# A change to a kernel

A Trainium2 kernel in Tile. Each change is traced through the code before it is run; then its result is given, and at the end why.

## The inputs

From the reference program:

~~~python
kernel_name = 'mk_conv_preact_d2_conv_nchw768_ffd36f'
def setup_inputs(seed: int = 0):
    np.random.seed(seed)
    _w = jnp.asarray
    def _rec_inputs():
        import jax
        import jax.numpy as jnp
        _gk = jax.random.key(seed)
        x = -0.0001538 + 1 * jax.random.normal(jax.random.fold_in(_gk, 1), (8, 768, 32, 32), jnp.float32)
        return x
    x = _rec_inputs()
    def _L0_conv_setup():
        import jax, jax.numpy as jnp
        import numpy as np
        NUM_HEADS = 12
        key = jax.random.key(seed)
        k1, k2, k3 = jax.random.split(key, 3)
        B, C, H, W = (8, 768, 32, 32)
        x = jax.random.normal(k1, (B, C, H, W), dtype=jnp.float32)
        W_qkv = jax.random.normal(k2, (3 * C, C), dtype=jnp.float32) * C ** (-0.5)
        W_proj = jax.random.normal(k3, (C, C), dtype=jnp.float32) * C ** (-0.5)
        b_proj = jnp.zeros((C,), dtype=jnp.float32)
        return {'x': x, 'W_qkv': W_qkv, 'W_proj': W_proj, 'b_proj': b_proj}
    _L0_conv_all = _L0_conv_setup()
    _L0_conv_in = {k: v for k, v in _L0_conv_all.items() if k in ('W_qkv', 'W_proj', 'b_proj', )}
    del _L0_conv_all
    def _L1_conv_setup():
        import jax, jax.numpy as jnp
        import numpy as np
        K = 7
        PAD = K // 2
        EPS = 1e-12
        def _offsets():
            offs = []
            offs += [(i, i) for i in range(K)]
            offs += [(i, K // 2) for i in range(K)]
            offs += [(i, K - 1 - i) for i in range(K)]
            offs += [(K // 2, i) for i in range(K)]
            return offs
        key = jax.random.key(seed)
        k1, k2, k3 = jax.random.split(key, 3)
        B, C, H, W = (8, 768, 64, 64)
        OUT_C = 768
        feature = jax.random.normal(k1, (B, C, H, W), dtype=jnp.float32)
        conv_w = jax.random.normal(k2, (OUT_C, C + 4 * K), dtype=jnp.float32) * 0.02
        conv_b = jax.random.normal(k3, (OUT_C,), dtype=jnp.float32) * 0.02
        return {'feature': feature, 'conv_w': conv_w, 'conv_b': conv_b}
    _L1_conv_all = _L1_conv_setup()
    _L1_conv_in = {k: v for k, v in _L1_conv_all.items() if k in ('conv_w', 'conv_b', )}
    del _L1_conv_all
    return {
        "x": x,
        "L0_conv_W_qkv": _L0_conv_in["W_qkv"],
        "L0_conv_W_proj": _L0_conv_in["W_proj"],
        "L0_conv_b_proj": _L0_conv_in["b_proj"],
        "L1_conv_conv_w": _L1_conv_in["conv_w"],
        "L1_conv_conv_b": _L1_conv_in["conv_b"],
    }
~~~

## The kernel

This version passes the check below.

~~~python
import concourse.bass as bass
import concourse.tile as tile
from concourse import bass_isa, mybir
from concourse._compat import with_exitstack
from concourse.masks import make_identity
F32 = mybir.dt.float32
AF = mybir.ActivationFunctionType
ALU = mybir.AluOpType
AX = mybir.AxisListType
PSUM = bass.MemoryType.PSUM
DRAM = bass.MemoryType.DRAM
P = 128
NB, C, H, W = 8, 768, 32, 32
N = H * W
J = C // P
NH, HD = 12, 64
HP = NH // 2
MT = N // P
HF = N // 2
GN_EPS = 1e-5
NORM_EPS2 = 1e-24
STEP = (33, 32, 31, 1)
PAD = 99
WIN = P + PAD
ROW = PAD + N + PAD
NCORR = 28
NROW = 14
HH = NH // 2
STEPS = 4
AHEAD, LAG = 3, 4
TAIL = 13.0
EXP, SUM, STEP_US = 1.08, 1.28, 1.92
def windows(ap, *dims):
    return bass.AP(tensor=ap.tensor, offset=ap.offset, ap=[list(d) for d in dims])
class Clock:
    def __init__(self):
        self.now, self.count, self.jobs = 0.0, 0, []
        self.act, self.rows, self.poll = 0.0, ([], []), lambda: None
    def after(self, us, job):
        self.count += 1
        self.jobs.append((self.now + us, self.count, job))
    def act_work(self, us, may, job, row=0):
        self.rows[row].append((us, may, job))
    def feed_act(self):
        while self.act <= self.now + 1.0:
            self.poll()
            firsts = [(row, row[0][1]()) for row in self.rows if row]
            can = [(max(at - self.act, 0.0) > 0.3, n) for n, (_, at) in enumerate(firsts) if at is not None]
            if not can:
                return
            row, at = firsts[min(can)[1]]
            us, _, job = row.pop(0)
            self.act = max(self.act, at, self.now - 2.0) + us
            job()
    def pass_time(self, us):
        until = self.now + us
        while True:
            self.feed_act()
            due = min(self.jobs, key=lambda j: j[:2], default=None)
            if due is None or due[0] > until:
                break
            self.jobs.remove(due)
            self.now = max(self.now, due[0])
            due[2]()
        self.now = until
        self.feed_act()
    def settle(self):
        while self.jobs:
            self.pass_time(1.0)
@with_exitstack
def two_layers(ctx, tc, x, wkv, wproj, bproj, wconv, wcorr, bconv, out):
    nc = tc.nc
    def pool(name, bufs, **kw):
        return ctx.enter_context(tc.tile_pool(name=name, bufs=bufs, **kw))
    const = pool("const", 1)
    xnpool = pool("xnpool", 1)
    x1pool = pool("x1pool", 1)
    fpool = pool("fpool", 1)
    vopool = pool("vopool", HP)
    o0pool = pool("o0pool", 1)
    wpool = pool("wpool", 2)
    bcpool = pool("bcpool", 4)
    bkpool = pool("bkpool", 2)
    expool = pool("expool", 2 * AHEAD)
    rdpool = pool("rdpool", 1)
    junkpool = pool("junkpool", 1)
    wk = pool("wk", 3)
    uvpool = pool("uvpool", 1)
    st = pool("st", 1)
    mm = pool("mm", 3, space=PSUM)
    avp = pool("avp", 2, space=PSUM)
    smp = pool("smp", 1, space=PSUM)
    dpool = pool("dpool", 4, space=DRAM)
    dconst = pool("dconst", 1, space=DRAM)
    ctx.enter_context(tc.manual_schedule())
    clock = Clock()
    later = clock
    ready = set()
    def work(shape, name):
        return wk.tile(shape, F32, tag="wk", name=name)
    def psum(shape, name):
        return mm.tile(shape, F32, tag="mm", name=name)
    def small(name):
        return smp.tile([P, 512], F32, tag="sm", name=name)
    xv = x.rearrange("b (p j) n -> b p j n", j=J)
    ov = out.rearrange("b (p j) n -> b p j n", j=J)
    def load(pl, tag, b):
        t = pl.tile([P, J, N], F32, tag=tag, name=f"{tag}{b}")
        for j in range(J):
            nc.sync.dma_start(out=t[:, j, :], in_=xv[b, :, j, :])
        return t
    kinds = {"k": wkv[:, :, 0:C], "v": wkv[:, :, C : 2 * C], "p": wproj, "c": wconv}
    uses = ["k", "v"]
    for b in range(NB + 1):
        uses += ["c"] * (b > 0) + ["k"] * (b + 1 < NB) + ["p"] * (b < NB) + ["v"] * (b + 1 < NB)
    loaded = []
    def load_weights(engine=None):
        if len(loaded) < len(uses):
            kind = uses[len(loaded)]
            w = wpool.tile([P, J * C], F32, tag="w", name=f"w{kind}{len(loaded)}")
            src = kinds[kind]
            if kind in "kv":
                w3 = w.rearrange("p (j c) -> p j c", j=J)
                for j in range(J):
                    (engine or nc.sync).dma_start(out=w3[:, j, :], in_=src[:, j, :])
            else:
                nc.sync.dma_start(out=w.rearrange("p (a i m) -> p a i m", a=J, i=J), in_=src)
            loaded.append((kind, w))
    used = []
    def weights(kind):
        used.append(kind)
        at, w = loaded[len(used) - 1]
        assert at == kind
        return w.rearrange("p (j c) -> p j c", j=J) if kind in "kv" else w.rearrange("p (a i m) -> p a i m", a=J, i=J)
    xn = load(xnpool, "xn", 0)
    load_weights(nc.scalar)
    load_weights(nc.scalar)
    ident = const.tile([P, P], F32, name="ident")
    make_identity(nc, ident)
    group = const.tile([P, P // 4, 4], F32, name="group")
    nc.gpsimd.memset(group, 0.25)
    for base, sign in ((0, 1), (3, -1)):
        nc.gpsimd.affine_select(
            out=group, in_=group, compare_op=ALU.is_ge, fill=0.0, base=base,
            pattern=[[-4 * sign, P // 4], [0, 4]], channel_multiplier=sign,
        )
    group_m = group.rearrange("p g r -> p (g r)")
    mask = const.tile([P, 4, 3], F32, name="mask")
    nc.gpsimd.memset(mask, 1.0)
    for q in range(0, P, W):
        for line, base, cm in ((0, W - 2, -1), (2, -1, 1), (3, W - 2, -1)):
            nc.gpsimd.affine_select(
                out=mask[q : q + W, line, :], in_=mask[q : q + W, line, :], compare_op=ALU.is_ge,
                fill=0.0, base=base, pattern=[[-1, 3]], channel_multiplier=cm,
            )
    mask_m = mask.rearrange("p l j -> p (l j)")
    neghalf = const.tile([P, 4], F32, name="neghalf")
    nc.gpsimd.memset(neghalf, -0.5)
    wcorr_sb = const.tile([P, J, P], F32, name="wcorr_sb")
    nc.gpsimd.memset(wcorr_sb, 0.0)
    cs = const.tile([P, 2, HF], F32, name="cs")
    nc.gpsimd.memset(cs, 0.0)
    bproj_sb = const.tile([P, J], F32, name="bproj_sb")
    bconv_sb = const.tile([P, J], F32, name="bconv_sb")
    nc.sync.dma_start(out=bproj_sb, in_=bproj)
    nc.sync.dma_start(out=bconv_sb, in_=bconv)
    nc.sync.dma_start(out=wcorr_sb[0:NCORR, :, :], in_=wcorr)
    rows = [dconst.tile([NROW, ROW], F32, name=f"rows{i}") for i in range(2)]
    zero = work([NROW, PAD], "zero")
    nc.vector.memset(zero, 0.0)
    for r in rows:
        nc.sync.dma_start(out=r[:, 0:PAD], in_=zero)
        nc.sync.dma_start(out=r[:, PAD + N : ROW], in_=zero)
    def gn_tile(name):
        return st.tile([P, 2 * J, 6], F32, tag="bn", bufs=2, name=name)
    def gn_stats(bn, t, j, hf):
        nc.vector.bn_stats(out=bn[:, 2 * j + hf, :], in_=t[:, j, hf * HF : (hf + 1) * HF])
    class Norm:
        def __init__(self, bn, name):
            self.name = name
            self.mv = st.tile([P, 2], F32, tag="mv", bufs=2, name=f"mv{name}")
            nc.vector.bn_aggr(out=self.mv, in_=bn)
        def means(self):
            name, mv = self.name, self.mv
            pm = small(f"pm{name}")
            nc.tensor.matmul(pm[:, 0:1], lhsT=group_m, rhs=mv[:, 0:1], start=True, stop=True)
            self.mean = st.tile([P, 1], F32, tag="mean", bufs=2, name=f"mean{name}")
            nc.vector.tensor_copy(self.mean, pm[:, 0:1])
            d = st.tile([P, 1], F32, tag="d", name=f"d{name}")
            nc.vector.tensor_tensor(d, mv[:, 0:1], self.mean, ALU.subtract)
            self.e = st.tile([P, 1], F32, tag="e", bufs=2, name=f"e{name}")
            nc.vector.scalar_tensor_tensor(self.e, d, d, mv[:, 1:2], ALU.mult, ALU.add)
        def spreads(self):
            name = self.name
            pv = small(f"pv{name}")
            nc.tensor.matmul(pv[:, 0:1], lhsT=group_m, rhs=self.e, start=True, stop=True)
            ve = st.tile([P, 1], F32, tag="ve", name=f"ve{name}")
            nc.vector.tensor_scalar(ve, pv[:, 0:1], GN_EPS, None, ALU.add)
            self.rstd = st.tile([P, 1], F32, tag="rstd", bufs=2, name=f"rstd{name}")
            nc.gpsimd.tensor_tensor(self.rstd, ve, neghalf[:, 0:1], ALU.pow)
        def apply(self, to, src):
            for j in range(J):
                nc.vector.tensor_scalar(to[:, j, :], src[:, j, :], self.mean, self.rstd, ALU.subtract, ALU.mult)
    def first_norm(b, xn, wait):
        bn = gn_tile(f"bn1_{b}")
        for j in range(J):
            for hf in range(2):
                gn_stats(bn, xn, j, hf)
        norm = Norm(bn, f"a{b}")
        later.after(wait, norm.means)
        later.after(wait + 4.0, norm.spreads)
        def apply():
            norm.apply(xn, xn)
            ready.add(("xn", b))
        later.after(wait + 6.0, apply)
    def head_m2(bn, m2, name):
        d = st.tile([P, MT * HH], F32, tag="hd", name=f"hd{name}")
        s = st.tile([P, MT * HH], F32, tag="hs", name=f"hs{name}")
        nc.vector.tensor_tensor(d, bn[:, :, 1], bn[:, :, 4], ALU.subtract)
        nc.vector.tensor_tensor(s, bn[:, :, 2], bn[:, :, 5], ALU.add)
        nc.vector.tensor_tensor(d, d, d, ALU.mult)
        nc.vector.scalar_tensor_tensor(m2.rearrange("p t h -> p (t h)"), d, float(HD // 4), s, ALU.mult, ALU.add)
    def to_rows(cols, dr, name):
        pt = small(f"pt{name}")
        nc.tensor.transpose(pt[0 : MT * HH, 0:P], cols.rearrange("p t h -> p (t h)"), ident)
        rs = work([MT * HH, P], f"rs{name}")
        nc.vector.tensor_copy(rs, pt[0 : MT * HH, 0:P])
        for t in range(MT):
            nc.sync.dma_start(out=dr[:, t * P : (t + 1) * P], in_=rs[t * HH : (t + 1) * HH, :])
    class Layer0:
        def __init__(self, b, xn, kind):
            self.b, self.xn, self.kind = b, xn, kind
            self.m2, self.dr = [], []
        def group(self, half, t):
            b, kind = self.b, self.kind
            name = f"{kind}{b}_{half}_{t}"
            if half == 0 and t == 0:
                self.w = weights(kind)
            if t == 0:
                self.bn = st.tile([P, MT * HH, 6], F32, tag="hbn", name=f"{kind}bn{b}_{half}")
            ps = psum([P, 384], name)
            for j in range(J):
                nc.tensor.matmul(
                    ps, lhsT=self.xn[:, j, t * P : (t + 1) * P], rhs=self.w[:, j, half * 384 : half * 384 + 384],
                    start=j == 0, stop=j == J - 1,
                )
            self.keep(ps, half, t)
            for h in range(HH):
                nc.vector.bn_stats(out=self.bn[:, t * HH + h, :], in_=ps[:, h * HD : (h + 1) * HD])
            if t == MT - 1:
                m2 = st.tile([P, MT, HH], F32, tag=f"{kind}m2", bufs=4 if kind == "v" else 2, name=f"m2{name}")
                head_m2(self.bn, m2, name)
                self.m2.append(m2)
                self.dr.append(dpool.tile([HH, N], F32, tag=f"{kind}dr", name=f"dr{name}"))
                self.spread(half)
                if half == 1:
                    load_weights()
        def to_dram(self, cols, half):
            to_rows(cols, self.dr[half], f"{self.kind}{self.b}_{half}")
            ready.add((self.kind, self.b, half))
    class Keys(Layer0):
        def __init__(self, b, xn):
            super().__init__(b, xn, "k")
            self.nk = []
        def keep(self, ps, half, t):
            pass
        def spread(self, half):
            b, m2 = self.b, self.m2[half]
            top = st.tile([P, HH], F32, tag="top", name=f"top{b}_{half}")
            nc.vector.tensor_reduce(top, m2.rearrange("p t h -> p h t"), AX.X, ALU.max)
            most = st.tile([P, HH], F32, tag="most", name=f"most{b}_{half}")
            nc.gpsimd.partition_all_reduce(most, top, P, bass_isa.ReduceOp.max)
            nk = st.tile([P, MT, HH], F32, tag="nk", bufs=4, name=f"nk{b}_{half}")
            self.nk.append(nk)
            def scaled():
                for t in range(MT):
                    nc.vector.tensor_tensor(nk[:, t, :], m2[:, t, :], most, ALU.subtract)
                nc.vector.tensor_scalar(nk, nk, HD ** -0.5 / (HD - 1) ** 2, None, ALU.mult)
                later.after(5.0, lambda: self.to_dram(nk, half))
            later.after(2.0, scaled)
    class Values(Layer0):
        def __init__(self, b, xn):
            super().__init__(b, xn, "v")
            self.vt = [vopool.tile([P, MT, 2, HD], F32, tag="vo", name=f"v{b}_{hp}") for hp in range(HP)]
        def keep(self, ps, half, t):
            for i in range(3):
                to = self.vt[3 * half + i][:, t, :, :]
                at = ps[:, i * P : (i + 1) * P].rearrange("p (e d) -> p e d", e=2)
                if half == 0:
                    nc.scalar.copy(to, at)
                else:
                    nc.vector.tensor_copy(to, at)
        def spread(self, half):
            later.after(5.0, lambda: self.to_dram(self.m2[half], half))
    class Pair:
        def __init__(self, b, hp, keys, values, ot):
            half = hp // 3
            self.b, self.hp, self.half, self.vt, self.ot = b, hp, half, values.vt[hp], ot
            self.keys, self.values = keys, values
            self.rows_at = {}
            self.over, self.spread_at = False, None
            self.exs = {}
            self.passes = {"e": 0, "s": 0}
        def heads(self):
            return [(e, 2 * self.hp + e - HH * self.half) for e in range(2)]
        def rows(self, kind):
            pl, of = (bcpool, self.values) if kind == "c" else (bkpool, self.keys)
            out = []
            for e, h in self.heads():
                bc = pl.tile([P, N], F32, tag=f"b{kind}", name=f"b{kind}{self.b}_{self.hp}_{e}")
                nc.sync.dma_start(out=bc, in_=windows(of.dr[self.half][h : h + 1, :], (0, P), (1, N)))
                out.append(bc)
            setattr(self, f"b{kind}", out)
            self.rows_at[kind] = clock.now + 7.0
        def exponentials(self, t):
            self.exs[t] = []
            for e, h in self.heads():
                ex = expool.tile([P, N], F32, tag="ex", name=f"ex{self.b}_{self.hp}_{e}_{t}")
                nc.scalar.activation(ex, self.bc[e], AF.Exp, scale=self.keys.nk[self.half][:, t, h : h + 1])
                self.exs[t].append(ex)
            self.passes["e"] += 1
        def denominators(self, t, e):
            if t == 0 and e == 0:
                self.sums = st.tile([P, 2, MT], F32, tag="sums", bufs=2, name=f"sums{self.b}_{self.hp}")
            h = self.heads()[e][1]
            junk = junkpool.tile([P, N], mybir.dt.bfloat16, tag="junk", name=f"junk{self.b}_{self.hp}_{e}_{t}")
            nc.scalar.activation(
                junk, self.bk[e], AF.Exp, scale=self.values.m2[self.half][:, t, h : h + 1],
                accum_out=self.sums[:, e, t : t + 1],
            )
            self.passes["s"] += e
            if t == MT - 1 and e == 1:
                later.after(max(0.0, clock.act - clock.now) + 0.5, self.invert)
        def products(self, t):
            if t == 0:
                self.av = avp.tile([P, 2, HF], F32, tag="av", name=f"av{self.b}_{self.hp}")
            exs = self.exs.pop(t)
            for hf in range(2):
                for e in range(2):
                    nc.tensor.matmul(
                        self.av[e * HD : (e + 1) * HD, hf, :], lhsT=self.vt[:, t, e, :],
                        rhs=exs[e][:, hf * HF : (hf + 1) * HF], start=t == 0, stop=t == MT - 1,
                    )
            if t == MT - 1:
                self.over = True
                self.try_finish()
        def invert(self):
            self.inv = st.tile([P, 2 * MT], F32, tag="inv", bufs=2, name=f"inv{self.b}_{self.hp}")
            nc.vector.reciprocal(self.inv, self.sums.rearrange("p e t -> p (e t)"))
            later.after(4.0, self.spread)
        def spread(self):
            b, hp = self.b, self.hp
            self.spread_at = clock.now
            self.try_finish()
            pt = small(f"it{b}_{hp}")
            nc.tensor.transpose(pt[0 : 2 * MT, 0:P], self.inv, ident)
            row = work([2 * MT, P], f"ir{b}_{hp}")
            nc.vector.tensor_copy(row, pt[0 : 2 * MT, 0:P])
            dr = dpool.tile([2 * MT, P], F32, tag="inv", name=f"di{b}_{hp}")
            nc.sync.dma_start(out=dr, in_=row)
            self.rd = rdpool.tile([P, N], F32, tag="rd", name=f"rd{b}_{hp}")
            for e in range(2):
                nc.sync.dma_start(
                    out=self.rd[e * HD : (e + 1) * HD, :], in_=windows(dr[e * MT : e * MT + 1, :], (0, HD), (1, N))
                )
        def try_finish(self):
            if self.over and self.spread_at is not None:
                later.after(max(STEP_US + 1.0, self.spread_at + 6.5 - clock.now), self.finish)
        def finish(self):
            for hf in range(2):
                at = slice(hf * HF, (hf + 1) * HF)
                nc.vector.tensor_tensor(self.ot[:, at], self.av[:, hf, :], self.rd[:, at], ALU.mult)
            ready.add(("ot", self.b, self.hp))
    class Attention:
        def __init__(self, b, keys, values, ots):
            self.b = b
            self.pairs = [Pair(b, hp, keys, values, ots[hp]) for hp in range(HP)]
            self.made = self.done = self.summed = 0
            clock.poll = self.load_rows
            for pair in self.pairs:
                for t in range(MT):
                    self.exp_work(pair, t)
                    self.sum_work(pair, t)
        def sum_work(self, pair, t):
            for e in range(2):
                clock.act_work(
                    SUM, lambda: pair.rows_at.get("k"), lambda e=e: self.denominators(pair, t, e), 1
                )
        def denominators(self, pair, t, e):
            pair.denominators(t, e)
            self.summed += e
        def exp_work(self, pair, t):
            def may():
                if "c" not in pair.rows_at or self.made - self.done >= AHEAD or self.made - self.summed > LAG:
                    return None
                return max(pair.rows_at["c"], clock.now if self.made - self.done == AHEAD - 1 else 0.0)
            def job():
                pair.exponentials(t)
                self.made += 1
                self.exp_at = clock.act
            clock.act_work(2 * EXP, may, job)
        def load_rows(self):
            for hp, pair in enumerate(self.pairs):
                of = pair.values
                for kind, back, letter, count in (("c", 2, "v", "e"), ("k", 1, "k", "s")):
                    free = hp < back or self.pairs[hp - back].passes[count] == MT
                    if kind not in pair.rows_at and free and (letter, self.b, pair.half) in ready:
                        pair.rows(kind)
        def over(self):
            return self.done == HP * MT
        def can_run(self):
            return self.made >= self.done + AHEAD and self.exp_at <= clock.now + 1.0
        def run(self):
            hp, t0 = divmod(self.done, MT)
            for t in range(t0, t0 + STEPS):
                while t not in self.pairs[hp].exs:
                    clock.pass_time(0.25)
                self.pairs[hp].products(t)
                self.done += 1
                clock.pass_time(STEP_US)
    class Project:
        def __init__(self, b, ots, x1):
            self.b, self.ots, self.x1 = b, ots, x1
            self.bn = gn_tile(f"bn2_{b}")
        def start(self, n):
            hf, i = n // J, n % J
            if n == 0:
                self.w, self.ps = weights("p"), {}
            self.ps[n] = psum([P, HF], f"pr{self.b}_{n}")
            for hp in range(HP - 1):
                self.product(n, hp)
        def product(self, n, hp):
            hf, i = n // J, n % J
            nc.tensor.matmul(
                self.ps[n], lhsT=self.w[:, hp, i, :], rhs=self.ots[hp][:, hf * HF : (hf + 1) * HF],
                start=hp == 0, stop=hp == HP - 1,
            )
        def end(self, n):
            hf, i = n // J, n % J
            self.product(n, HP - 1)
            to = self.x1[:, i, hf * HF : (hf + 1) * HF]
            nc.vector.scalar_tensor_tensor(to, self.ps.pop(n), bproj_sb[:, i : i + 1], to, ALU.add, ALU.add)
            gn_stats(self.bn, self.x1, i, hf)
            if n == 2 * J - 1:
                load_weights()
    class Corr:
        def __init__(self, b, f):
            self.b, self.f = b, f
        def gram(self, t):
            b, f = self.b, self.f
            if t % 4 == 0:
                self.dd = st.tile([P, 4, NROW - 1], F32, tag="dd", bufs=2, name=f"dd{b}_{t}")
            n = min(WIN, N - t * P)
            ps = psum([P, WIN], f"gr{b}_{t}")
            for j in range(J):
                nc.tensor.matmul(
                    ps[:, :n], lhsT=f[:, j, t * P : (t + 1) * P], rhs=f[:, j, t * P : t * P + n],
                    start=j == 0, stop=j == J - 1,
                )
            if n < WIN:
                nc.vector.memset(ps[:, n:WIN], 0.0)
            for k, o in enumerate([0] + [s * j for s in STEP for j in (1, 2, 3)]):
                sc = st.tile([P, P], F32, tag="sc", name=f"sc{b}_{t}_{k}")
                nc.vector.tensor_tensor_reduce(
                    out=sc, in0=ps[:, o : o + P], in1=ident, scale=1.0, scalar=0.0,
                    op0=ALU.mult, op1=ALU.add, accum_out=self.dd[:, t % 4, k : k + 1],
                )
            if t % 4 == 3:
                self.scale(t // 4, self.dd)
        def scale(self, hf, dd):
            b = self.b
            m = st.tile([P, 4], F32, tag="m", name=f"m{b}_{hf}")
            nc.vector.tensor_scalar(m, dd[:, :, 0], NORM_EPS2, None, ALU.max)
            rn = st.tile([P, 4], F32, tag="rn", name=f"rn{b}_{hf}")
            nc.gpsimd.tensor_tensor(rn, m, neghalf, ALU.pow)
            def columns():
                dn = st.tile([P, 4, NROW], F32, tag="dn", bufs=2, name=f"dn{b}_{hf}")
                nc.vector.tensor_copy(dn[:, :, 0], rn)
                nc.vector.tensor_tensor(dn[:, :, 13], dd[:, :, 0], rn, ALU.mult)
                for q in range(4):
                    nc.vector.scalar_tensor_tensor(
                        dn[:, q, 1:13], dd[:, q, 1:13], rn[:, q : q + 1], mask_m, ALU.mult, ALU.mult
                    )
                later.after(5.0, lambda: to_dram(dn))
            def to_dram(dn):
                pt = small(f"ct{b}_{hf}")
                nc.tensor.transpose(pt[0 : 4 * NROW, 0:P], dn.rearrange("p q r -> p (q r)"), ident)
                cr = work([4 * NROW, P], f"cr{b}_{hf}")
                nc.vector.tensor_copy(cr, pt[0 : 4 * NROW, 0:P])
                for q in range(4):
                    at = PAD + hf * HF + q * P
                    nc.sync.dma_start(out=rows[b % 2][:, at : at + P], in_=cr[q * NROW : (q + 1) * NROW, :])
                if hf == 1:
                    self.gather()
            later.after(2.5, columns)
        def gather(self, hf=0):
            b, r = self.b, rows[self.b % 2]
            at = PAD + hf * HF
            u = cs[0:NCORR, hf, :]
            v = uvpool.tile([NCORR, HF], F32, tag="uv", name=f"v{b}_{hf}")
            nc.sync.dma_start(out=u[0:12, :], in_=r[1:13, at : at + HF])
            nc.sync.dma_start(out=v[12:28, :], in_=windows(r[0:1, at:], (0, 16), (1, HF)))
            nc.sync.dma_start(out=u[24:28, :], in_=windows(r[13:14, at:], (0, 4), (1, HF)))
            for line, s in enumerate(STEP):
                k = 3 * line
                nc.sync.dma_start(out=v[k : k + 3, :], in_=windows(r[0:1, at + s :], (s, 3), (1, HF)))
                nc.sync.dma_start(
                    out=u[12 + k : 15 + k, :], in_=windows(r[1 + k : 2 + k, at - s :], (ROW - s, 3), (1, HF))
                )
            def product():
                nc.vector.tensor_tensor(u, u, v, ALU.mult)
                ready.add(("cs", b, hf))
                if hf == 0:
                    self.gather(1)
            later.after(6.0, product)
    class Conv:
        def __init__(self, b, f, x1, after):
            self.b, self.f, self.x1, self.after = b, f, x1, after
            self.parts = {(n, part) for n in range(2 * J) for part in "fc"}
        def corr(self, ps, n, start):
            nc.tensor.matmul(ps, lhsT=wcorr_sb[:, n % J, :], rhs=cs[:, n // J, :], start=start, stop=True)
        def group(self, n):
            hf, i = n // J, n % J
            at = slice(hf * HF, (hf + 1) * HF)
            joined = ("cs", self.b, hf) in ready
            if n == 0:
                self.w = weights("c")
            ps = psum([P, HF], f"cv{self.b}_{n}")
            for j in range(J):
                nc.tensor.matmul(
                    ps, lhsT=self.w[:, j, i, :], rhs=self.f[:, j, at], start=j == 0, stop=j == J - 1 and not joined
                )
            if joined:
                self.corr(ps, n, False)
            to = self.x1[:, i, at]
            nc.vector.scalar_tensor_tensor(to, ps, bconv_sb[:, i : i + 1], to, ALU.add, ALU.add)
            self.done(n, "fc" if joined else "f")
            if n == 2 * J - 1:
                load_weights()
            return None if joined else (0.9, ("cs", self.b, hf), lambda: self.late(n))
        def late(self, n):
            hf, i = n // J, n % J
            ps = psum([P, HF], f"cc{self.b}_{n}")
            self.corr(ps, n, True)
            to = self.x1[:, i, hf * HF : (hf + 1) * HF]
            nc.vector.tensor_tensor(to, ps, to, ALU.add)
            self.done(n, "c")
        def done(self, n, parts):
            hf = n // J
            self.parts -= {(n, part) for part in parts}
            if not any(m // J == hf for m, _ in self.parts):
                at = slice(hf * HF, (hf + 1) * HF)
                nc.sync.dma_start(out=ov[self.b, :, :, at], in_=self.x1[:, :, at])
            if not self.parts:
                later.after(12.0, self.after)
    def always(unit):
        return lambda: unit() and None
    def layer0_units(of, halves, gate=None):
        return [(3.9, gate, always(lambda half=half, t=t: of.group(half, t))) for half in halves for t in range(MT)]
    def layer1_units(b, f, x1, after):
        corr, conv = Corr(b, f), Conv(b, f, x1, after)
        out = []
        for n in range(2 * J):
            if n < MT:
                out.append((2.4, None, always(lambda t=n: corr.gram(t))))
            out.append((5.2, None, lambda n=n: conv.group(n)))
        return out
    def do(unit):
        more = unit[2]()
        clock.pass_time(unit[0])
        return [more] if more else []
    def pick(rest, last):
        can = [n for n, r in enumerate(rest) if r[1] is None or r[1] in ready]
        other = [n for n in can if rest[n][0] > 1.0 or last > 1.0]
        return rest.pop((other or can)[0]) if can else None
    def work_off(rest, attention=None):
        last = 9.0
        while rest or (attention and not attention.over()):
            if attention and not attention.over():
                clock.feed_act()
                if attention.can_run():
                    attention.run()
                    last = 9.0
                    continue
                if sum(r[0] for r in rest) <= TAIL:
                    clock.pass_time(0.5)
                    continue
            unit = pick(rest, last)
            if unit is None:
                clock.pass_time(0.5)
            else:
                last = unit[0]
                rest[:0] = do(unit)
    first_norm(0, xn, 1.0)
    clock.settle()
    x1s = [load(x1pool, "x1", 0)]
    keys, values = Keys(0, xn), Values(0, xn)
    first = layer0_units(keys, (0,)) + layer0_units(values, (0,))
    work_off(first)
    f = None
    for b in range(NB + 1):
        rest, attention = [], None
        if b == 0:
            rest += layer0_units(keys, (1,))
        if b < NB:
            ots = [o0pool.tile([P, N], F32, tag="o0", name=f"o0_{b}")]
            ots += [values.vt[hp].rearrange("p t r d -> p (t r d)") for hp in range(HP - 1)]
            rest += layer0_units(values, (1,))
            attention = Attention(b, keys, values, ots)
        if b:
            rest += layer1_units(b - 1, f, x1, (lambda b=b: x1s.append(load(x1pool, "x1", b))) if b < NB else bool)
        if b + 1 < NB:
            def next_image(b=b):
                t = load(xnpool, "xn", b + 1)
                next_keys.xn = t
                clock.after(14.0, lambda: first_norm(b + 1, t, 10.0))
            next_keys = Keys(b + 1, None)
            last = next(n for n, r in enumerate(rest) if n + 1 == MT * (1 + (b == 0)))
            us, gate, unit = rest[last]
            rest[last] = (us, gate, always(lambda unit=unit: (unit(), next_image())))
            rest += layer0_units(next_keys, (0, 1), ("xn", b + 1))
        work_off(rest, attention)
        if b < NB:
            while len(x1s) <= b:
                clock.pass_time(0.5)
            x1 = x1s[b]
            project = Project(b, ots, x1)
            for n in range(3):
                project.start(n)
                clock.pass_time(4.3)
            while ("ot", b, HP - 1) not in ready:
                clock.pass_time(0.5)
            for n in range(2 * J):
                if n > 2:
                    project.start(n)
                project.end(n)
                clock.pass_time(5.2 if n > 2 else 0.9)
            norm = Norm(project.bn, f"b{b}")
            later.after(3.0, norm.means)
            later.after(6.0, norm.spreads)
            f = fpool.tile([P, J, N], F32, tag="f", name=f"f{b}")
            later.after(8.0, lambda: norm.apply(f, x1))
            if b + 1 < NB:
                keys, values = next_keys, Values(b + 1, xn=next_keys.xn)
                work_off(layer0_units(values, (0,)))
            else:
                clock.settle()
    clock.settle()
def kernel(**inputs):
    import numpy as _np
    import concourse.bacc as _bacc
    from concourse.bass_utils import run_bass_kernel_spmd as _run
    a = {k: _np.asarray(v) for k, v in inputs.items()}
    lines, ahead = range(4), range(1, 4)
    order = [7 * l + 3 + j for l in lines for j in ahead]
    order += [7 * l + 3 - j for l in lines for j in ahead]
    order += [7 * l + 3 for l in lines]
    w = a["L1_conv_conv_w"]
    arrays = {
        "x": a["x"].reshape(NB, C, N),
        "wkv": a["L0_conv_W_qkv"][C:].T.reshape(P, J, 2 * C),
        "wproj": a["L0_conv_W_proj"].reshape(P, J, HP, P).transpose(3, 2, 1, 0),
        "bproj": a["L0_conv_b_proj"].reshape(P, J),
        "wconv": w[:, :C].reshape(P, J, P, J).transpose(2, 3, 1, 0),
        "wcorr": w[:, C:][:, order].reshape(P, J, NCORR).transpose(2, 1, 0),
        "bconv": a["L1_conv_conv_b"].reshape(P, J),
    }
    arrays = {f"in_{k}_dram": _np.ascontiguousarray(v) for k, v in arrays.items()}
    nc = _bacc.Bacc("TRN2", target_bir_lowering=False, num_devices=1)
    args = [
        nc.dram_tensor(k, v.shape, mybir.dt.from_np(v.dtype), kind="ExternalInput").ap() for k, v in arrays.items()
    ]
    args.append(nc.dram_tensor("out_0_dram", (NB, C, N), F32, kind="ExternalOutput").ap())
    with tile.TileContext(nc) as tc:
        two_layers(tc, *args)
    r = _run(nc, [arrays], core_ids=[0])
    return r.results[0]["out_0_dram"].reshape(NB, C, H, W)
~~~

## The check

Each version is built for the chip and then run in the instruction-level simulator with its race detector on. The run must end, and the outputs must be finite and agree with the reference within bounds. A version can fail by a data race, a semaphore race, a deadlock, NaN or inf, wrong values, a read of memory that it has not written, or a refusal by the build. The simulator fills memory that was never written with NaN and refuses most reads of bytes that still belong to an earlier tile. Tile gives a tile its slot at its first write; tiles of one tag take their slots in the order in which the code first writes them, while other ready work may be reordered; a deadlock over slots is found when the kernel is built. The race detector takes semaphore waits and drains, with what follows from them, as order. Queue order serves between TensorE's matmuls and transposes, except in the row-tile case below; on another engine it does not order a compute instruction's write after an earlier compute instruction's read, whatever the distance. It also counts as data races, when nothing orders them, two engines on one PSUM bank and 32-partition quadrant, reads included; two matmuls from different row tiles of one tiling mode into one bank and quadrant; and two Pool instructions in which different Q7 cores both read or both write the same 16 partitions, the cores being counted from each operand's start partition. A wait on an engine's compute instruction covers its earlier compute instructions. Most reads of SBUF or PSUM bytes last written under another tensor's name are refused, padding included.

## Change 1, to the kernel above

~~~diff
--- before.py
+++ after.py
@@ -25,9 +25,11 @@
 ROW = PAD + N + PAD
 NCORR = 28
 NROW = 14
+RG, RW = 3, 32
 HH = NH // 2
 STEPS = 4
-AHEAD, LAG = 3, 4
+AHEAD = 3
+SUMMED = 2
 TAIL = 13.0
 EXP, SUM, STEP_US = 1.08, 1.28, 1.92
 def windows(ap, *dims):
@@ -35,21 +37,19 @@
 class Clock:
     def __init__(self):
         self.now, self.count, self.jobs = 0.0, 0, []
-        self.act, self.rows, self.poll = 0.0, ([], []), lambda: None
+        self.act, self.row = 0.0, []
     def after(self, us, job):
         self.count += 1
         self.jobs.append((self.now + us, self.count, job))
-    def act_work(self, us, may, job, row=0):
-        self.rows[row].append((us, may, job))
+    def act_work(self, us, may, job):
+        self.row.append((us, may, job))
     def feed_act(self):
-        while self.act <= self.now + 1.0:
-            self.poll()
-            firsts = [(row, row[0][1]()) for row in self.rows if row]
-            can = [(max(at - self.act, 0.0) > 0.3, n) for n, (_, at) in enumerate(firsts) if at is not None]
-            if not can:
+        while self.row and self.act <= self.now + 1.0:
+            us, may, job = self.row[0]
+            at = may()
+            if at is None:
                 return
-            row, at = firsts[min(can)[1]]
-            us, _, job = row.pop(0)
+            self.row.pop(0)
             self.act = max(self.act, at, self.now - 2.0) + us
             job()
     def pass_time(self, us):
@@ -104,10 +104,10 @@
         return smp.tile([P, 512], F32, tag="sm", name=name)
     xv = x.rearrange("b (p j) n -> b p j n", j=J)
     ov = out.rearrange("b (p j) n -> b p j n", j=J)
-    def load(pl, tag, b):
+    def load(pl, tag, b, engines=(nc.sync,)):
         t = pl.tile([P, J, N], F32, tag=tag, name=f"{tag}{b}")
         for j in range(J):
-            nc.sync.dma_start(out=t[:, j, :], in_=xv[b, :, j, :])
+            engines[j % len(engines)].dma_start(out=t[:, j, :], in_=xv[b, :, j, :])
         return t
     kinds = {"k": wkv[:, :, 0:C], "v": wkv[:, :, C : 2 * C], "p": wproj, "c": wconv}
     uses = ["k", "v"]
@@ -132,7 +132,7 @@
         at, w = loaded[len(used) - 1]
         assert at == kind
         return w.rearrange("p (j c) -> p j c", j=J) if kind in "kv" else w.rearrange("p (a i m) -> p a i m", a=J, i=J)
-    xn = load(xnpool, "xn", 0)
+    xn = load(xnpool, "xn", 0, (nc.sync, nc.scalar))
     load_weights(nc.scalar)
     load_weights(nc.scalar)
     ident = const.tile([P, P], F32, name="ident")
@@ -154,17 +154,20 @@
                 fill=0.0, base=base, pattern=[[-1, 3]], channel_multiplier=cm,
             )
     mask_m = mask.rearrange("p l j -> p (l j)")
+    ones = const.tile([P, HD], F32, name="ones")
+    nc.gpsimd.memset(ones, 1.0)
     neghalf = const.tile([P, 4], F32, name="neghalf")
     nc.gpsimd.memset(neghalf, -0.5)
-    wcorr_sb = const.tile([P, J, P], F32, name="wcorr_sb")
+    wcorr_sb = const.tile([RG * RW, J, P], F32, name="wcorr_sb")
     nc.gpsimd.memset(wcorr_sb, 0.0)
-    cs = const.tile([P, 2, HF], F32, name="cs")
+    cs = const.tile([RG * RW, 2, HF], F32, name="cs")
     nc.gpsimd.memset(cs, 0.0)
     bproj_sb = const.tile([P, J], F32, name="bproj_sb")
     bconv_sb = const.tile([P, J], F32, name="bconv_sb")
     nc.sync.dma_start(out=bproj_sb, in_=bproj)
     nc.sync.dma_start(out=bconv_sb, in_=bconv)
-    nc.sync.dma_start(out=wcorr_sb[0:NCORR, :, :], in_=wcorr)
+    for r in range(RG):
+        nc.sync.dma_start(out=wcorr_sb[r * RW : r * RW + NCORR, :, :], in_=wcorr)
     rows = [dconst.tile([NROW, ROW], F32, name=f"rows{i}") for i in range(2)]
     zero = work([NROW, PAD], "zero")
     nc.vector.memset(zero, 0.0)
@@ -297,6 +300,7 @@
             half = hp // 3
             self.b, self.hp, self.half, self.vt, self.ot = b, hp, half, values.vt[hp], ot
             self.keys, self.values = keys, values
+            self.summed = b in (0, NB - 1) and hp >= SUMMED
             self.rows_at = {}
             self.over, self.spread_at = False, None
             self.exs = {}
@@ -319,17 +323,17 @@
                 nc.scalar.activation(ex, self.bc[e], AF.Exp, scale=self.keys.nk[self.half][:, t, h : h + 1])
                 self.exs[t].append(ex)
             self.passes["e"] += 1
-        def denominators(self, t, e):
-            if t == 0 and e == 0:
+        def denominators(self, t):
+            if t == 0:
                 self.sums = st.tile([P, 2, MT], F32, tag="sums", bufs=2, name=f"sums{self.b}_{self.hp}")
-            h = self.heads()[e][1]
-            junk = junkpool.tile([P, N], mybir.dt.bfloat16, tag="junk", name=f"junk{self.b}_{self.hp}_{e}_{t}")
-            nc.scalar.activation(
-                junk, self.bk[e], AF.Exp, scale=self.values.m2[self.half][:, t, h : h + 1],
-                accum_out=self.sums[:, e, t : t + 1],
-            )
-            self.passes["s"] += e
-            if t == MT - 1 and e == 1:
+            for e, h in self.heads():
+                junk = junkpool.tile([P, N], mybir.dt.bfloat16, tag="junk", name=f"junk{self.b}_{self.hp}_{e}_{t}")
+                nc.scalar.activation(
+                    junk, self.bk[e], AF.Exp, scale=self.values.m2[self.half][:, t, h : h + 1],
+                    accum_out=self.sums[:, e, t : t + 1],
+                )
+            self.passes["s"] += 1
+            if t == MT - 1:
                 later.after(max(0.0, clock.act - clock.now) + 0.5, self.invert)
         def products(self, t):
             if t == 0:
@@ -341,13 +345,34 @@
                         self.av[e * HD : (e + 1) * HD, hf, :], lhsT=self.vt[:, t, e, :],
                         rhs=exs[e][:, hf * HF : (hf + 1) * HF], start=t == 0, stop=t == MT - 1,
                     )
-            if t == MT - 1:
+            if self.summed:
+                if t == 0:
+                    self.acc = [bkpool.tile([P, N], F32, tag="bk", name=f"acc{self.b}_{self.hp}_{e}") for e in range(2)]
+                for acc, ex in zip(self.acc, exs):
+                    if t == 0:
+                        nc.vector.tensor_copy(acc, ex)
+                    else:
+                        nc.vector.tensor_tensor(acc, acc, ex, ALU.add)
+                if t == MT - 1:
+                    later.after(6.0, self.sum_up)
+            elif t == MT - 1:
                 self.over = True
                 self.try_finish()
+        def sum_up(self):
+            self.rd = rdpool.tile([P, N], F32, tag="rd", name=f"rd{self.b}_{self.hp}")
+            for hf in range(2):
+                at = slice(hf * HF, (hf + 1) * HF)
+                den = psum([P, HF], f"den{self.b}_{self.hp}_{hf}")
+                for e in range(2):
+                    nc.tensor.matmul(
+                        den[e * HD : (e + 1) * HD, :], lhsT=ones, rhs=self.acc[e][:, at], start=True, stop=True
+                    )
+                nc.vector.reciprocal(self.rd[:, at], den)
+            later.after(3.0, self.finish)
         def invert(self):
             self.inv = st.tile([P, 2 * MT], F32, tag="inv", bufs=2, name=f"inv{self.b}_{self.hp}")
             nc.vector.reciprocal(self.inv, self.sums.rearrange("p e t -> p (e t)"))
-            later.after(4.0, self.spread)
+            later.after(4.0 if self.hp == HP - 1 else 7.0, self.spread)
         def spread(self):
             b, hp = self.b, self.hp
             self.spread_at = clock.now
@@ -375,46 +400,42 @@
         def __init__(self, b, keys, values, ots):
             self.b = b
             self.pairs = [Pair(b, hp, keys, values, ots[hp]) for hp in range(HP)]
-            self.made = self.done = self.summed = 0
-            clock.poll = self.load_rows
-            for pair in self.pairs:
-                for t in range(MT):
+            self.made = self.done = 0
+            for k in range(HP * MT // STEPS):
+                hp, t0 = divmod(k * STEPS, MT)
+                pair = self.pairs[hp]
+                for t in range(t0, t0 + AHEAD):
                     self.exp_work(pair, t)
-                    self.sum_work(pair, t)
-        def sum_work(self, pair, t):
-            for e in range(2):
-                clock.act_work(
-                    SUM, lambda: pair.rows_at.get("k"), lambda e=e: self.denominators(pair, t, e), 1
-                )
-        def denominators(self, pair, t, e):
-            pair.denominators(t, e)
-            self.summed += e
+                for t in range(t0, t0 + STEPS) if not pair.summed else ():
+                    clock.act_work(2 * SUM, lambda pair=pair: pair.rows_at.get("k"), lambda pair=pair, t=t: pair.denominators(t))
+                for t in range(t0 + AHEAD, t0 + STEPS):
+                    self.exp_work(pair, t)
         def exp_work(self, pair, t):
             def may():
-                if "c" not in pair.rows_at or self.made - self.done >= AHEAD or self.made - self.summed > LAG:
+                if "c" not in pair.rows_at or self.made - self.done >= AHEAD:
                     return None
                 return max(pair.rows_at["c"], clock.now if self.made - self.done == AHEAD - 1 else 0.0)
             def job():
                 pair.exponentials(t)
                 self.made += 1
-                self.exp_at = clock.act
             clock.act_work(2 * EXP, may, job)
         def load_rows(self):
             for hp, pair in enumerate(self.pairs):
                 of = pair.values
-                for kind, back, letter, count in (("c", 2, "v", "e"), ("k", 1, "k", "s")):
+                for kind, back, letter, count in (("c", 2, "v", "e"), ("k", 1, "k", "s"))[: 1 if pair.summed else 2]:
                     free = hp < back or self.pairs[hp - back].passes[count] == MT
                     if kind not in pair.rows_at and free and (letter, self.b, pair.half) in ready:
                         pair.rows(kind)
         def over(self):
             return self.done == HP * MT
         def can_run(self):
-            return self.made >= self.done + AHEAD and self.exp_at <= clock.now + 1.0
+            hp, t = divmod(self.done, MT)
+            pair = self.pairs[hp]
+            passed = pair.summed or pair.passes["s"] >= t + STEPS
+            return self.made >= self.done + AHEAD and passed and clock.act <= clock.now + 1.0
         def run(self):
             hp, t0 = divmod(self.done, MT)
             for t in range(t0, t0 + STEPS):
-                while t not in self.pairs[hp].exs:
-                    clock.pass_time(0.25)
                 self.pairs[hp].products(t)
                 self.done += 1
                 clock.pass_time(STEP_US)
@@ -474,7 +495,7 @@
             rn = st.tile([P, 4], F32, tag="rn", name=f"rn{b}_{hf}")
             nc.gpsimd.tensor_tensor(rn, m, neghalf, ALU.pow)
             def columns():
-                dn = st.tile([P, 4, NROW], F32, tag="dn", bufs=2, name=f"dn{b}_{hf}")
+                dn = st.tile([P, 4, NROW], F32, tag="dn", name=f"dn{b}_{hf}")
                 nc.vector.tensor_copy(dn[:, :, 0], rn)
                 nc.vector.tensor_tensor(dn[:, :, 13], dd[:, :, 0], rn, ALU.mult)
                 for q in range(4):
@@ -509,7 +530,9 @@
                 )
             def product():
                 nc.vector.tensor_tensor(u, u, v, ALU.mult)
-                ready.add(("cs", b, hf))
+                for r in range(1, RG):
+                    nc.sync.dma_start(out=cs[r * RW : r * RW + NCORR, hf, :], in_=u)
+                later.after(4.0, lambda: ready.add(("cs", b, hf)))
                 if hf == 0:
                     self.gather(1)
             later.after(6.0, product)
@@ -517,39 +540,39 @@
         def __init__(self, b, f, x1, after):
             self.b, self.f, self.x1, self.after = b, f, x1, after
             self.parts = {(n, part) for n in range(2 * J) for part in "fc"}
-        def corr(self, ps, n, start):
-            nc.tensor.matmul(ps, lhsT=wcorr_sb[:, n % J, :], rhs=cs[:, n // J, :], start=start, stop=True)
         def group(self, n):
             hf, i = n // J, n % J
             at = slice(hf * HF, (hf + 1) * HF)
-            joined = ("cs", self.b, hf) in ready
             if n == 0:
                 self.w = weights("c")
             ps = psum([P, HF], f"cv{self.b}_{n}")
             for j in range(J):
-                nc.tensor.matmul(
-                    ps, lhsT=self.w[:, j, i, :], rhs=self.f[:, j, at], start=j == 0, stop=j == J - 1 and not joined
-                )
-            if joined:
-                self.corr(ps, n, False)
+                nc.tensor.matmul(ps, lhsT=self.w[:, j, i, :], rhs=self.f[:, j, at], start=j == 0, stop=j == J - 1)
             to = self.x1[:, i, at]
             nc.vector.scalar_tensor_tensor(to, ps, bconv_sb[:, i : i + 1], to, ALU.add, ALU.add)
-            self.done(n, "fc" if joined else "f")
+            self.done(n, "f")
             if n == 2 * J - 1:
                 load_weights()
-            return None if joined else (0.9, ("cs", self.b, hf), lambda: self.late(n))
-        def late(self, n):
+        def corr(self, n):
             hf, i = n // J, n % J
-            ps = psum([P, HF], f"cc{self.b}_{n}")
-            self.corr(ps, n, True)
-            to = self.x1[:, i, hf * HF : (hf + 1) * HF]
-            nc.vector.tensor_tensor(to, ps, to, ALU.add)
-            self.done(n, "c")
+            pss = [psum([P, HF], f"cc{self.b}_{n}_{r}") for r in range(RG)]
+            for r, ps in enumerate(pss):
+                nc.tensor.matmul(
+                    ps, lhsT=wcorr_sb[r * RW : (r + 1) * RW, i + r, :], rhs=cs[r * RW : (r + 1) * RW, hf, :],
+                    start=True, stop=True, tile_position=(r * RW, 0),
+                )
+            for r, ps in enumerate(pss):
+                to = self.x1[:, i + r, hf * HF : (hf + 1) * HF]
+                nc.vector.tensor_tensor(to, ps, to, ALU.add)
+                self.done(n + r, "c")
         def done(self, n, parts):
             hf = n // J
             self.parts -= {(n, part) for part in parts}
-            if not any(m // J == hf for m, _ in self.parts):
-                at = slice(hf * HF, (hf + 1) * HF)
+            at = slice(hf * HF, (hf + 1) * HF)
+            if self.b == NB - 1:
+                if not any(m == n for m, _ in self.parts):
+                    nc.sync.dma_start(out=ov[self.b, :, n % J, at], in_=self.x1[:, n % J, at])
+            elif not any(m // J == hf for m, _ in self.parts):
                 nc.sync.dma_start(out=ov[self.b, :, :, at], in_=self.x1[:, :, at])
             if not self.parts:
                 later.after(12.0, self.after)
@@ -563,20 +586,21 @@
         for n in range(2 * J):
             if n < MT:
                 out.append((2.4, None, always(lambda t=n: corr.gram(t))))
-            out.append((5.2, None, lambda n=n: conv.group(n)))
-        return out
+            out.append((5.2, None, always(lambda n=n: conv.group(n))))
+        return [(1.5, ("cs", b, n // J), always(lambda n=n: conv.corr(n))) for n in range(0, 2 * J, RG)] + out
     def do(unit):
         more = unit[2]()
         clock.pass_time(unit[0])
         return [more] if more else []
     def pick(rest, last):
         can = [n for n, r in enumerate(rest) if r[1] is None or r[1] in ready]
-        other = [n for n in can if rest[n][0] > 1.0 or last > 1.0]
+        other = [n for n in can if rest[n][0] > 2.0 or last > 2.0]
         return rest.pop((other or can)[0]) if can else None
     def work_off(rest, attention=None):
         last = 9.0
         while rest or (attention and not attention.over()):
             if attention and not attention.over():
+                attention.load_rows()
                 clock.feed_act()
                 if attention.can_run():
                     attention.run()
@@ -608,7 +632,7 @@
             rest += layer0_units(values, (1,))
             attention = Attention(b, keys, values, ots)
         if b:
-            rest += layer1_units(b - 1, f, x1, (lambda b=b: x1s.append(load(x1pool, "x1", b))) if b < NB else bool)
+            rest += layer1_units(b - 1, f, x1, (lambda b=b: x1s.append(load(x1pool, "x1", b))) if b + 1 < NB else bool)
         if b + 1 < NB:
             def next_image(b=b):
                 t = load(xnpool, "xn", b + 1)
@@ -619,6 +643,9 @@
             us, gate, unit = rest[last]
             rest[last] = (us, gate, always(lambda unit=unit: (unit(), next_image())))
             rest += layer0_units(next_keys, (0, 1), ("xn", b + 1))
+        elif b < NB:
+            us, gate, unit = rest[MT - 1]
+            rest[MT - 1] = (us, gate, always(lambda unit=unit: (unit(), x1s.append(load(xnpool, "xn", b)))))
         work_off(rest, attention)
         if b < NB:
             while len(x1s) <= b:
~~~

### Trace

1. The diff in order.
- Constants: `RG, RW = 3, 32`, `SUMMED = 2`; `LAG` goes.
- `Clock` keeps one ACT row and no poll.
- `load` takes engines; image 0 alternates sync and scalar queues.
- `ones` [128,64] is added; `wcorr_sb` and `cs` become 96 partitions, with three copies of the weights.
- `Pair` gets `summed` (images 0 and 7, pairs 2 to 5): `acc` under tag "bk", `sum_up` with `den` under tag "mm", and `rd` written by VectorE.
- The delay before `spread` becomes 7.0 except for the last pair.
- `Attention` queues blocks of four steps.
- `dn` drops to one buffer.
- `product` copies `cs` by DMA.
- `Conv.corr` runs three row tiles.
- The last image stores per column.
- x1 of image 7 goes into the xn slot.

2. Space. In bytes per partition: xn, x1, f, vo and ex are 5 × 24576 = 122880; w 36864; o0 and rd 8192; bc and bk 24576; junk and uv 4096; wk 1536. That is 198144. Const with 32-byte padding: 512+512+64+32+3072+4096+32+32+256 = 8608. The st pool adds to about 5920 with `dn` at 224. The total is 212672, against about 212,800. The passing code stood at 212640, so the growth is 32 bytes and fewer than 200 remain. PSUM is unchanged: mm 3, av 4, sm 1, eight banks.

3. ACT row. One block of an unsummed pair queues exp t0..t0+2, four `denominators`, then exp t0+3. Does `self.exs.pop(t)` ever miss? `can_run` asks `made >= done + AHEAD`, `passes["s"] >= t + STEPS` and `clock.act <= clock.now + 1.0`. After the first product, `done` rises and `pass_time` feeds exp t0+3, which is then at the head. First block: made 3, sums 4, run; exp 3 is made after product 0 and popped at the fourth step. A middle block is alike. The last block (t0=4, pair 5) has exps 4, 5 and 6 made earlier and 7 made in the run. For summed pairs the row holds only exps, up to AHEAD in front; even at act = now+1 the first feed happens at step one. No key error follows. `passes["s"] += 1` per t reaches 8, matching `== MT`.

4. Row loading. `load_rows` now runs only from `work_off`, which is also where `can_run` is asked; a head-of-row wait for "k" rows is thus served on the next trip. Half-1 rows need the half-1 units, which stand first in `rest` with more than 13 µs behind them, so TAIL does not starve them.

5. Slots of `acc`. Pair 2's first `tensor_copy(acc, ex)` needs pair 1's bk tiles, whose last ACT reads precede pair 1's final run. Between summed pairs: product 7 of pair 2 at T, `sum_up` at T+6; pair 3 can start near T+3.9, before `sum_up`. VectorE then stops at acc3_0 until the `den` matmuls have read acc2. Does TensorE reach them? In between stand only pair 3's products t=0 and maybe t=1, whose ex tiles were made ahead; av3 needs pair 1's `finish`, about 15 µs after its last run began, while pair 3 begins at least 23 µs after. Two `den` tiles need mm slots, and any earlier unit was evacuated by VectorE before the stopped copy. So TensorE passes and frees acc2.

6. Could a clock job between the copy and `sum_up` close a cycle? It would need TensorE work fed by VectorE work queued after acc3_0, or two "sm" tiles inside about 2 µs. `means` to `spreads` is 4.0 apart, and `columns` and `scaled` lead their transposes by 5.0. The producers of "sm" tiles in images 0 and 7 are several units apart. None fits the window.

7. `den` against `project.start`. Three starts hold all mm slots. After pair 5, product 7 at T, start(0) no sooner than T+1.92, start(1) no sooner than T+6.22; `sum_up` at T+6 comes before. The two dens are released by `reciprocal`, queued at once, so starts 1 and 2 follow. `finish` comes at T+9, and the loop waits for `("ot", b, HP - 1)`.

8. Values of the sum. ex[k, q] is summed over t in `acc`, then over partitions by `ones`, giving the column sums on 64 output partitions per head. That is the denominator the other path takes through the symmetric roles of key and value rows. The two `den` matmuls write different quadrants, so the Trainium skill's page on PSUM keeps their `first_mm` clears apart. The `reciprocal` has one PSUM input and an SBUF output, which is legal.

9. `rd` has one buffer. Pair 1's `finish` is queued well before pair 2's `sum_up`; summed pairs are at least 15 µs apart, with `finish` 3 µs after `sum_up`. In middle images the 7.0 delay puts pair 4's `finish` about 15 µs after its last run starts, ahead of pair 5's `spread`, since each ACT-bound block takes longer than 15 µs.

10. Row tiles. `n` runs 0,3,6,9, `i` is 0 or 3, and i+r is at most 5; partitions start at 0, 32 and 64, matching `tile_position`. The Trainium skill's PSUM page warns of two row tiles in one bank; here each r has its own mm tile, hence its own bank, and reuse waits for the VectorE read. Rows 28 to 31 of each group are zero from the memsets under the same names. `cs` copies are read only after `ready` puts `corr` later in code, and Tile orders the DMA before the matmul. The local `r` in `product` does not touch the outer `r`.

11. Conv bookkeeping. `corr` and `group` add to x1 in either order. `parts` empties a half once; for image 7 column n is stored when both its parts are gone. `bool` as `after` is callable. The cost 1.5 falls under the new 2.0 threshold.

12. x1 of image 7. `rest[MT - 1]` is the last half-1 values unit, the last reader of xn7; the load follows it and Tile waits for the slot. x1s holds indices 0 to 6 from `b + 1 < NB`, then 7. The name "xn7" appears twice; the passing code already gives `v0_0` to both vopool and uvpool, so a repeated name builds, though there across pools.

13. `dn` with one buffer: hf 1's `columns` follows hf 0's `to_dram` by about four gram and conv units. `ones` is a Pool memset from partition 0, as the memsets of `mask` and `neghalf` are, so the cores of these memsets agree.

14. Weighing: no certain fault was found. The riskiest new access is acc of the next pair taking its slot before `sum_up` has read the old one; it is closed by the `den` matmuls needing nothing from VectorE behind that copy. The narrow space margin comes second. The forecast is that the version will pass.

Verdict before the run: it passes the check (chance of passing: 77 in 100).

### Result

The version passed the check.

## Why change 1 passed

A near version deadlocked:

~~~text
DeadlockException: Deadlock detected!
Tile acc0_2_1_1056 (needed by I-1058, InstTensorCopy from kernel.py::355) is waiting for a slot of tag 'bk' of pool 'bkpool' (bufs=2); all of that tag's slots are held by acc0_2_0_1055, bk0_1_1_806.
Tile ex0_2_1_3_1077 (needed by I-1078, InstActivation from kernel.py::325) is waiting for a slot of tag 'ex' of pool 'expool' (bufs=6); all of that tag's slots are held by ex0_2_0_1_983, ex0_2_0_2_1009, ex0_2_0_3_1075, ex0_2_1_0_953, ex0_2_1_1_985, ex0_2_1_2_1011.
If the tiles on a line above must be live at the same time, raise bufs= for their tag or give some of them another tag.
  line 711, in kernel: with tile.TileContext(nc) as tc:
~~~

From that version to this one (the hunks that bear on the fault; 2 others are left out):

~~~diff
--- before.py
+++ after.py
@@ -29,5 +29,5 @@
 HH = NH // 2
 STEPS = 4
-AHEAD, LAG = 3, 4
+AHEAD = 3
 SUMMED = 2
 TAIL = 13.0
@@ -38,19 +38,17 @@
     def __init__(self):
         self.now, self.count, self.jobs = 0.0, 0, []
-        self.act, self.rows, self.poll = 0.0, ([], []), lambda: None
+        self.act, self.row = 0.0, []
     def after(self, us, job):
         self.count += 1
         self.jobs.append((self.now + us, self.count, job))
-    def act_work(self, us, may, job, row=0):
-        self.rows[row].append((us, may, job))
+    def act_work(self, us, may, job):
+        self.row.append((us, may, job))
     def feed_act(self):
-        while self.act <= self.now + 1.0:
-            self.poll()
-            firsts = [(row, row[0][1]()) for row in self.rows if row]
-            can = [(max(at - self.act, 0.0) > 0.3, n) for n, (_, at) in enumerate(firsts) if at is not None]
-            if not can:
+        while self.row and self.act <= self.now + 1.0:
+            us, may, job = self.row[0]
+            at = may()
+            if at is None:
                 return
-            row, at = firsts[min(can)[1]]
-            us, _, job = row.pop(0)
+            self.row.pop(0)
             self.act = max(self.act, at, self.now - 2.0) + us
             job()
@@ -326,15 +324,15 @@
                 self.exs[t].append(ex)
             self.passes["e"] += 1
-        def denominators(self, t, e):
-            if t == 0 and e == 0:
+        def denominators(self, t):
+            if t == 0:
                 self.sums = st.tile([P, 2, MT], F32, tag="sums", bufs=2, name=f"sums{self.b}_{self.hp}")
-            h = self.heads()[e][1]
-            junk = junkpool.tile([P, N], mybir.dt.bfloat16, tag="junk", name=f"junk{self.b}_{self.hp}_{e}_{t}")
-            nc.scalar.activation(
-                junk, self.bk[e], AF.Exp, scale=self.values.m2[self.half][:, t, h : h + 1],
-                accum_out=self.sums[:, e, t : t + 1],
-            )
-            self.passes["s"] += e
-            if t == MT - 1 and e == 1:
+            for e, h in self.heads():
+                junk = junkpool.tile([P, N], mybir.dt.bfloat16, tag="junk", name=f"junk{self.b}_{self.hp}_{e}_{t}")
+                nc.scalar.activation(
+                    junk, self.bk[e], AF.Exp, scale=self.values.m2[self.half][:, t, h : h + 1],
+                    accum_out=self.sums[:, e, t : t + 1],
+                )
+            self.passes["s"] += 1
+            if t == MT - 1:
                 later.after(max(0.0, clock.act - clock.now) + 0.5, self.invert)
         def products(self, t):
@@ -403,26 +401,17 @@
             self.b = b
             self.pairs = [Pair(b, hp, keys, values, ots[hp]) for hp in range(HP)]
-            self.made = self.done = self.summed = 0
-            clock.poll = self.load_rows
-            for pair in self.pairs:
-                for t in range(MT):
+            self.made = self.done = 0
+            for k in range(HP * MT // STEPS):
+                hp, t0 = divmod(k * STEPS, MT)
+                pair = self.pairs[hp]
+                for t in range(t0, t0 + AHEAD):
                     self.exp_work(pair, t)
-                    self.sum_work(pair, t)
-        def sum_work(self, pair, t):
-            for e in range(2):
-                if pair.summed:
-                    clock.act_work(0.0, lambda: 0.0, lambda e=e: self.skip(e), 1)
-                    continue
-                clock.act_work(
-                    SUM, lambda: pair.rows_at.get("k"), lambda e=e: self.denominators(pair, t, e), 1
-                )
-        def skip(self, e):
-            self.summed += e
-        def denominators(self, pair, t, e):
-            pair.denominators(t, e)
-            self.summed += e
+                for t in range(t0, t0 + STEPS) if not pair.summed else ():
+                    clock.act_work(2 * SUM, lambda pair=pair: pair.rows_at.get("k"), lambda pair=pair, t=t: pair.denominators(t))
+                for t in range(t0 + AHEAD, t0 + STEPS):
+                    self.exp_work(pair, t)
         def exp_work(self, pair, t):
             def may():
-                if "c" not in pair.rows_at or self.made - self.done >= AHEAD or self.made - self.summed > LAG:
+                if "c" not in pair.rows_at or self.made - self.done >= AHEAD:
                     return None
                 return max(pair.rows_at["c"], clock.now if self.made - self.done == AHEAD - 1 else 0.0)
@@ -442,10 +430,11 @@
             return self.done == HP * MT
         def can_run(self):
-            return self.made >= self.done + AHEAD and self.exp_at <= clock.now + 1.0
+            hp, t = divmod(self.done, MT)
+            pair = self.pairs[hp]
+            passed = pair.summed or pair.passes["s"] >= t + STEPS
+            return self.made >= self.done + AHEAD and passed and clock.act <= clock.now + 1.0
         def run(self):
             hp, t0 = divmod(self.done, MT)
             for t in range(t0, t0 + STEPS):
-                while t not in self.pairs[hp].exs:
-                    clock.pass_time(0.25)
                 self.pairs[hp].products(t)
                 self.done += 1
~~~

The weak place is the start of pair 2 in image 0. Its `acc` tiles are named from `bkpool`, two slots, and take the slots that pair 1's `bk` rows leave.

In the near version exponentials and denominators are separate rows. The limit `self.made - self.summed > LAG` with `LAG` 4 still lets exponential 3 of pair 2 out when made is 19 and summed is 15, so one denominator step of pair 1 may be queued later.

The message shows the result. `acc0_2_0_1055` has its slot, and `acc0_2_1_1056` (I-1058) waits for the one held by `bk0_1_1_806`. I-1058 is the copy that reads `ex0_2_1_0_953`, so that ex slot stays held, and I-1078 on ScalarE waits for one. With summed at least 15, the only read of `bk0_1_1` that can be left is `denominators` at t=7, e=1; the slot is still held, so that read stands behind I-1078. `tc.manual_schedule()` makes ScalarE issue its instructions in the order written, so the cycle closes.

Here one row fixes the order: the loop `for t in range(t0, t0 + STEPS) if not pair.summed else ():` queues pair 1's denominators 4 to 7 before any exponential of pair 2. `passed = pair.summed or pair.passes["s"] >= t + STEPS` also holds pair 1's products 4 to 7 until those sums are issued. No read of `bk0_1_1` can then stand behind an exponential of pair 2.

On a chip. No chip run of this version is shown, and a pass in the simulator leaves that open.

The trace in hindsight. The forecast was right. Steps 3 and 5 decided it: step 3 quotes the `passes["s"]` gate, and step 5 says of pair 1's bk tiles that their "last ACT reads precede pair 1's final run". That is the boundary where the near version locked, but step 5 gives it a clause, and step 14 ranks the boundary between two summed pairs as the riskiest instead.

Step 6 is false in "`means` to `spreads` is 4.0 apart": that is `first_norm`; after the projection they are queued at 3.0 and 6.0, so 3.0 apart, though no `acc` copy of a summed pair is waiting then.

The times of steps 5 and 6 are also too narrow. A run ends at T+1.92 and `can_run` may hold there, so three products of pair 3 can precede `sum_up`, not two, and the window can reach 4.08 µs instead of about 2. That is just past the 4.0 of `first_norm`, so step 6 does not rule the cycle out in general; the pass shows only that it did not close here.

The pass settles the doubts about the few spare bytes, the repeated name `xn7` and the single `dn` buffer, as far as the check goes.

To carry over. When, under `tc.manual_schedule()`, new tiles reuse a tag whose old tiles another engine still reads, check that those last reads are queued ahead of every instruction on that engine that waits, through any slot, for the new tiles' writers. A lag limit that leaves even one read behind can be enough to deadlock.
